# Two modulated transformer layers: causal then full attention, each with feed-forward

A Trainium2 kernel in Tile, and a series of changes to it. Each change is traced through the code, then its result is given.

The kernel keeps all 2048 tokens of `x`, the column operand `colT` and the values `v` in SBUF and works in four chunks of 512 tokens per layer. For each chunk, `normed` produces a transposed, modulated activation, the projections fill `colT`, `v` and `r1`, and `attend` adds the attention output to `x` before `feed_forward` adds its own; layer 1 fills all of `colT` and `v` first. Inside `attend`, `maxima` finds row maxima for one group of four heads and folds them into `r2`, while `products` runs the exponentials and the value matmuls of the preceding group, interleaved through two generators. Matmul results go through three two-bank PSUM slots of tag `"s"` and two one-bank slots of tag `"av"`; `wm`, `e`, `aT` and `hidden` share the slots of tag `"p"`. Dependencies between tile accesses, and the release of a slot after all accessors of its tile, order the engines.

## The inputs

The reference program's inputs, by name, type and shape:

~~~text
L0_attn_x: float32 [1, 2048, 256]
L0_attn_q_w: float32 [256, 256]
L0_attn_q_b: float32 [256]
L0_attn_k_w: float32 [256, 256]
L0_attn_k_b: float32 [256]
L0_attn_v_w: float32 [256, 256]
L0_attn_v_b: float32 [256]
L0_attn_o_w: float32 [256, 256]
L0_attn_o_b: float32 [256]
L0_ffn_gate_w: float32 [704, 256]
L0_ffn_up_w: float32 [704, 256]
L0_ffn_down_w: float32 [256, 704]
L0_ffn_gate_s: float32 [704]
L0_ffn_up_s: float32 [704]
L0_ffn_down_s: float32 [256]
L0_c: float32 [1, 256]
L0_wmod: float32 [256, 1536]
L1_attn_wq: float32 [256, 256]
L1_attn_bq: float32 [256]
L1_attn_wk: float32 [256, 256]
L1_attn_bk: float32 [256]
L1_attn_wv: float32 [256, 256]
L1_attn_bv: float32 [256]
L1_attn_wo: float32 [256, 256]
L1_attn_bo: float32 [256]
L1_ffn_gate_w: float32 [8, 256]
L1_ffn_shared_wg: float32 [352, 256]
L1_ffn_shared_wu: float32 [352, 256]
L1_ffn_shared_wd: float32 [256, 352]
L1_ffn_exp_wg: float32 [8, 176, 256]
L1_ffn_exp_wu: float32 [8, 176, 256]
L1_ffn_exp_wd: float32 [8, 256, 176]
L1_c: float32 [1, 256]
L1_wmod: float32 [256, 1536]
~~~

## The kernel

This version passes the check below.

~~~python
from contextlib import ExitStack
from itertools import zip_longest
import numpy as np
import concourse.bass as bass
import concourse.tile as tile
from concourse import mybir
from concourse._compat import with_exitstack
F32 = mybir.dt.float32
AF = mybir.ActivationFunctionType
ALU = mybir.AluOpType
AX = mybir.AxisListType
PSUM = bass.MemoryType.PSUM
P = 128
T = 2048
D = 256
H = 16
HD = 16
SLOT = 32
AUG = 18
NG = 4
CH = 512
NCH = T // CH
TPC = CH // P
FF0 = 704
NE = 8
FFE = 176
FFS = 352
FF1 = NE * FFE + FFS
EPS = 1e-5
BIG = float(2.0**100)
SCALES = (HD**-0.5, D**-0.5)
def _chunks(n):
    return [(f, min(P, n - f * P)) for f in range((n + P - 1) // P)]
@with_exitstack
def kernel_body(ctx: ExitStack, tc: tile.TileContext, a: dict, out: bass.AP):
    nc = tc.nc
    const = ctx.enter_context(tc.tile_pool(name="const", bufs=1))
    keep = ctx.enter_context(tc.tile_pool(name="keep", bufs=1))
    wpool = ctx.enter_context(tc.tile_pool(name="w", bufs=1))
    hpool = ctx.enter_context(tc.tile_pool(name="h", bufs=4))
    apool = ctx.enter_context(tc.tile_pool(name="attn", bufs=1))
    r2pool = ctx.enter_context(tc.tile_pool(name="r2", bufs=2))
    ppool = ctx.enter_context(tc.tile_pool(name="p", bufs=4))
    tmp = ctx.enter_context(tc.tile_pool(name="tmp", bufs=2))
    small = ctx.enter_context(tc.tile_pool(name="small", bufs=2))
    ps = ctx.enter_context(tc.tile_pool(name="ps", bufs=3, space=PSUM))
    pav = ctx.enter_context(tc.tile_pool(name="pav", bufs=2, space=PSUM))
    def pst():
        t = ps.tile([P, 2, CH], F32, tag="s", name="s")
        return t
    x = keep.tile([P, T // P, D], F32, name="x")
    xin = a["x"].rearrange("(t p) d -> p t d", p=P)
    xout = out.rearrange("b (t p) d -> p (b t) d", p=P)
    def load(name, shape, eng=None, src=None):
        t = const.tile(shape, F32, name=name)
        (eng or nc.sync).dma_start(out=t, in_=a[name] if src is None else src)
        return t
    cT = [load(f"c{l}", [P, 2]) for l in range(2)]
    ident = load("ident", [P, P])
    nc.sync.dma_start(out=x[:, 0:TPC, :], in_=xin[:, 0:TPC, :])
    wm = {}
    def load_mod(l, third):
        t = ppool.tile([P, 2, CH], F32, tag="p", name="wm")
        nc.sync.dma_start(
            out=t,
            in_=a[f"wmod{l}"][:, third * CH : (third + 1) * CH].rearrange("(k p) f -> p k f", p=P),
        )
        wm[l, third] = t
    for third in range(3):
        load_mod(0, third)
    mask_r = load("mask_r", [P, P], nc.gpsimd)
    mask_c = load("mask_c", [P, P], nc.gpsimd)
    cbias = load("cbias", [P, 16], nc.gpsimd)
    jsel = load("jsel", [1, P], nc.gpsimd)
    jrow = load("jrow", [1, CH], nc.gpsimd)
    tri = load("tri", [P, NE, NE], nc.gpsimd)
    sel = load("sel", [P, 3, P], nc.gpsimd)
    rb = [load(f"rb{l}", [P, NG], nc.gpsimd) for l in range(2)]
    cb = [load(f"cb{l}", [P, NCH, NG], nc.gpsimd) for l in range(2)]
    gs = load("gs", [P, 6], nc.gpsimd)
    us = load("us", [P, 6], nc.gpsimd)
    half = const.tile([P, TPC], F32, name="half")
    nc.gpsimd.memset(half, -0.5)
    rs = const.tile([P, TPC, 4, SLOT], F32, name="rs")
    nc.gpsimd.memset(rs, 0.0)
    nc.gpsimd.memset(rs[:, :, :, 17:18], -1.0)
    wtok = const.tile([P, TPC, 4, SLOT], F32, name="wtok")
    nc.gpsimd.memset(wtok, 0.0)
    colT = keep.tile([P, NG, T], F32, name="colT")
    v = keep.tile([P, T // P, H * SLOT], F32, name="v")
    nc.gpsimd.memset(v, 1.0)
    wts = {}
    def load_attn_weights(l, eng):
        for n, w in (("wr", H * SLOT), ("wc", H * SLOT), ("wv", D), ("wo", D)):
            t = wpool.tile([P, 2, w], F32, tag=n, name=n)
            eng.dma_start(out=t, in_=a[f"{n}{l}"].rearrange("(k p) f -> p k f", p=P))
            wts[n] = t
        for n in ("vb", "ob"):
            t = wpool.tile([P, D], F32, tag=n, name=n)
            eng.dma_start(out=t, in_=a[f"{n}{l}"].partition_broadcast(P))
            wts[n] = t
        ga = gates[l, 0]
        nc.gpsimd.tensor_tensor(wts["wo"], wts["wo"], ga.unsqueeze(1).to_broadcast([P, 2, D]), ALU.mult)
        nc.gpsimd.tensor_tensor(wts["ob"], wts["ob"], ga, ALU.mult)
    def load_ffn_weights(l, eng):
        ff = (FF0, FF1)[l]
        n = ff // P
        rest = ff - n * P
        for name in ("wg", "wu"):
            t = wpool.tile([P, 2, ff], F32, tag=name, name=name)
            eng.dma_start(out=t, in_=a[f"{name}{l}"].rearrange("(k p) f -> p k f", p=P))
            wts[name] = t
        wd = wpool.tile([P, n + 1, D], F32, tag="wd", name="wd")
        src = a[f"wd{l}"]
        eng.dma_start(out=wd[:, 0:n, :], in_=src[0 : n * P, :].rearrange("(f p) d -> p f d", p=P))
        eng.dma_start(out=wd[:rest, n, :], in_=src[n * P : ff, :])
        wts["wd"] = wd
        gb = gates[l, 1]
        if l == 0:
            ds = wpool.tile([P, D], F32, tag="ds", name="ds")
            eng.dma_start(out=ds, in_=a["ds"].partition_broadcast(P))
            nc.gpsimd.tensor_tensor(ds, ds, gb, ALU.mult)
            gb = ds
        else:
            gw = wpool.tile([P, 2, NE], F32, tag="gw", name="gw")
            eng.dma_start(out=gw, in_=a["gw"].rearrange("(k p) e -> p k e", p=P))
            wts["gw"] = gw
        nc.gpsimd.tensor_tensor(
            wd[:, 0:n, :], wd[:, 0:n, :], gb.unsqueeze(1).to_broadcast([P, n, D]), ALU.mult
        )
        nc.gpsimd.tensor_tensor(wd[:rest, n, :], wd[:rest, n, :], gb[:rest, :], ALU.mult)
    mod, gates = {}, {}
    for l in range(2):
        sc = small.tile([P, 2], F32, tag="sc", name="sc")
        nc.scalar.activation(sc, cT[l], AF.Silu)
        scb = tmp.tile([P, 2, P], F32, tag="x1", name="scb")
        nc.vector.tensor_copy(scb, sc.unsqueeze(2).to_broadcast([P, 2, P]))
        if l == 1:
            for third in range(3):
                load_mod(1, third)
        m = const.tile([P, 4, 2], F32, name=f"mod{l}")
        cols = pst()
        for third, start, n in ((0, 0, 4), (1, 256, 2), (2, 0, 2)):
            w = wm[l, third]
            at = {0: 0, 1: 4, 2: 6}[third]
            for i in range(n):
                for k in range(2):
                    nc.tensor.matmul(
                        cols[:, 0, at + i : at + i + 1],
                        w[:, k, start + i * P : start + (i + 1) * P],
                        sc[:, k : k + 1],
                        start=(k == 0),
                        stop=(k == 1),
                    )
        nc.vector.tensor_copy(m.rearrange("p a b -> p (a b)"), cols[:, 0, 0:8])
        for i in (1, 3):
            nc.vector.tensor_scalar(m[:, i, :], m[:, i, :], 1.0, None, ALU.add)
        mod[l] = m
        rows = pst()
        for i, (third, start) in enumerate(((1, 0), (2, 256))):
            w = wm[l, third]
            for k in range(2):
                nc.tensor.matmul(
                    rows[:, i, 0:D], scb[:, k, :], w[:, k, start : start + D], start=(k == 0), stop=(k == 1)
                )
        for i in range(2):
            g = const.tile([P, D], F32, name=f"gate{l}{i}")
            sign = tmp.tile([P, D], F32, tag="x1", name="sign")
            mag = tmp.tile([P, D], F32, tag="x1", name="mag")
            nc.vector.tensor_scalar(sign, rows[:, i, 0:D], 0.0, 2.0, ALU.is_ge, ALU.mult)
            nc.vector.tensor_scalar(sign, sign, -1.0, None, ALU.add)
            nc.vector.tensor_tensor(mag, rows[:, i, 0:D], sign, ALU.mult)
            nc.vector.scalar_tensor_tensor(g, mag, 0.25, sign, ALU.max, ALU.mult)
            gates[l, i] = g
    load_attn_weights(0, nc.gpsimd)
    for c in range(1, NCH):
        nc.sync.dma_start(out=x[:, c * TPC : (c + 1) * TPC, :], in_=xin[:, c * TPC : (c + 1) * TPC, :])
    load_ffn_weights(0, nc.sync)
    def normed(l, c, which):
        st = small.tile([P, TPC, 6], F32, tag="st", name="st")
        mv = small.tile([P, TPC, 2], F32, tag="mv", name="mv")
        rstd = small.tile([P, TPC], F32, tag="rstd", name="rstd")
        for t in range(TPC):
            nc.vector.bn_stats(st[:, t, :], x[:, c * TPC + t, :])
        for t in range(TPC):
            nc.vector.bn_aggr(mv[:, t, :], st[:, t, :])
        nc.gpsimd.tensor_scalar(rstd, mv[:, :, 1], EPS, None, ALU.add)
        nc.gpsimd.tensor_tensor(rstd, rstd, half, ALU.pow)
        s = pst()
        for t in range(TPC):
            xn = tmp.tile([P, D], F32, tag="x1", name="xn")
            nc.vector.tensor_scalar(
                xn, x[:, c * TPC + t, :], mv[:, t, 0:1], rstd[:, t : t + 1], ALU.subtract, ALU.mult
            )
            for k in range(2):
                nc.tensor.transpose(s[:, k, t * P : (t + 1) * P], xn[:, k * P : (k + 1) * P], ident)
        hT = hpool.tile([P, 2, CH], F32, tag="hT", name="hT")
        m = mod[l]
        for k in range(2):
            nc.scalar.activation(
                hT[:, k, :],
                s[:, k, :],
                AF.Identity,
                bias=m[:, 2 * which, k : k + 1],
                scale=m[:, 2 * which + 1, k : k + 1],
            )
        return hT
    def project_cols(l, c, hT):
        tok = slice(c * CH, (c + 1) * CH)
        for gg in range(NG // 2):
            s = pst()
            for i in range(2):
                g = 2 * gg + i
                for k in range(2):
                    nc.tensor.matmul(
                        s[:, i, :],
                        wts["wc"][:, k, g * P : (g + 1) * P],
                        hT[:, k, :],
                        start=(k == 0),
                        stop=(k == 1 and l == 1),
                    )
                if l == 0:
                    nc.tensor.matmul(s[:, i, :], jsel, jrow, start=False, stop=True)
                nc.scalar.activation(
                    colT[:, g, tok], s[:, i, :], AF.Identity, bias=cb[l][:, c, g : g + 1], scale=1.0
                )
        for tt in range(TPC // 2):
            s = pst()
            for i in range(2):
                t = 2 * tt + i
                for k in range(2):
                    nc.tensor.matmul(
                        s[:, i, 0:D],
                        hT[:, k, t * P : (t + 1) * P],
                        wts["wv"][:, k, :],
                        start=(k == 0),
                        stop=(k == 1),
                    )
                nc.vector.tensor_tensor(
                    v[:, c * TPC + t, :].rearrange("p (h s) -> p h s", s=SLOT)[:, :, 0:HD],
                    s[:, i, 0:D].rearrange("p (h d) -> p h d", d=HD),
                    wts["vb"].rearrange("p (h d) -> p h d", d=HD),
                    ALU.add,
                )
    def project_rows(l, c, hT):
        r1 = apool.tile([P, NG, CH], F32, tag="r1", name="r1")
        for gg in range(NG // 2):
            s = pst()
            for i in range(2):
                g = 2 * gg + i
                for k in range(2):
                    nc.tensor.matmul(
                        s[:, i, :],
                        wts["wr"][:, k, g * P : (g + 1) * P],
                        hT[:, k, :],
                        start=(k == 0),
                        stop=(k == 1),
                    )
                nc.vector.tensor_scalar(
                    r1[:, g, :], s[:, i, :], rb[l][:, g : g + 1], SCALES[l], ALU.add, ALU.mult
                )
        return r1
    def slot(h):
        return slice(SLOT * h, SLOT * h + AUG)
    def attend(l, c, r1):
        causal = l == 0
        njc = c + 1 if causal else NCH
        nj = TPC * njc
        attn = apool.tile([P, TPC, D], F32, tag="attn", name="attn")
        def maxima(g, r2s):
            mx = small.tile([P, TPC, 4, NCH], F32, tag="mx", name="mx")
            for t in range(TPC):
                for jc in range(njc):
                    diag = causal and jc == c
                    w = P * (t + 1) if diag else CH
                    pair = [pst(), pst()]
                    for h in range(4):
                        nc.tensor.matmul(
                            pair[h // 2][:, h % 2, 0:w],
                            r1[slot(h), g, t * P : (t + 1) * P],
                            colT[slot(h), g, jc * CH : jc * CH + w],
                            start=True,
                            stop=not diag,
                        )
                    if diag:
                        for h in range(4):
                            nc.tensor.matmul(
                                pair[h // 2][:, h % 2, w - P : w], ident, mask_r, start=False, stop=True
                            )
                    for i in range(2):
                        nc.vector.tensor_reduce(
                            mx[:, t, 2 * i : 2 * i + 2, jc], pair[i][:, :, 0:w], AX.X, ALU.max
                        )
                    yield
            neg = small.tile([P, TPC, 4], F32, tag="neg", name="neg")
            nc.vector.tensor_reduce(neg, mx[:, :, :, 0:njc], AX.X, ALU.max, negate=True)
            nc.vector.tensor_scalar(
                rs[:, :, :, 16], neg, float(CH * c + CH // 2 - T // 2) if causal else 0.0, None, ALU.add
            )
            s = pst()
            for t in range(TPC):
                nc.tensor.transpose(
                    s[:, 0, t * P : (t + 1) * P], rs[:, t, :, :].rearrange("p h s -> p (h s)"), ident
                )
            r2 = r2pool.tile([P, CH], F32, tag="r2", name="r2")
            nc.vector.tensor_tensor(r2, s[:, 0, :], r1[:, g, :], ALU.add)
            r2s[g] = r2
        def products(g, r2s):
            r2 = r2s[g]
            av = pav.tile([P, CH], F32, tag="av", name="av")
            def scores(bj):
                off = max(0, P * (bj - TPC * c)) if causal else 0
                diag = causal and bj >= TPC * c
                pair = [pst(), pst()]
                for h in range(4):
                    nc.tensor.matmul(
                        pair[h // 2][:, h % 2, off:CH],
                        colT[slot(h), g, bj * P : (bj + 1) * P],
                        r2[slot(h), off:CH],
                        start=True,
                        stop=not diag,
                    )
                if diag:
                    for h in range(4):
                        nc.tensor.matmul(
                            pair[h // 2][:, h % 2, off : off + P], ident, mask_c, start=False, stop=True
                        )
                es = []
                for i in range(2):
                    e = ppool.tile([P, 2, CH], F32, tag="p", name="e")
                    k = bj - TPC * c + 12
                    nc.scalar.activation(
                        e[:, :, off:CH],
                        pair[i][:, :, off:CH],
                        AF.Exp,
                        bias=cbias[:, k : k + 1] if causal else 0.0,
                    )
                    es.append(e)
                return off, es
            def values(bj, off, es):
                for h in range(4):
                    nc.tensor.matmul(
                        av[SLOT * h : SLOT * (h + 1), off:CH],
                        v[:, bj, (4 * g + h) * SLOT : (4 * g + h + 1) * SLOT],
                        es[h // 2][:, h % 2, off:CH],
                        start=(bj == 0),
                        stop=(bj == nj - 1),
                    )
            ready = scores(0)
            for bj in range(nj):
                following = scores(bj + 1) if bj + 1 < nj else None
                values(bj, *ready)
                ready = following
                yield
            avs = tmp.tile([P, CH], F32, tag="avs", name="avs")
            nc.scalar.copy(avs, av)
            s = pst()
            for t in range(TPC):
                nc.tensor.transpose(s[:, 0, t * P : (t + 1) * P], avs[:, t * P : (t + 1) * P], ident)
            sv = s[:, 0, :].rearrange("p (t h s) -> p t h s", t=TPC, h=4)
            rec = small.tile([P, TPC, 4], F32, tag="rec", name="rec")
            nc.vector.reciprocal(rec, sv[:, :, :, HD])
            nc.vector.tensor_tensor(
                attn[:, :, g * 64 : (g + 1) * 64].rearrange("p t (h d) -> p t h d", d=HD),
                sv[:, :, :, 0:HD],
                rec.unsqueeze(3).to_broadcast([P, TPC, 4, HD]),
                ALU.mult,
            )
        r2s = {}
        for g in range(NG + 1):
            running = [products(g - 1, r2s)] if g else []
            if g < NG:
                running.append(maxima(g, r2s))
            for _ in zip_longest(*running):
                pass
        s = pst()
        for k in range(2):
            for t in range(TPC):
                nc.tensor.transpose(s[:, k, t * P : (t + 1) * P], attn[:, t, k * P : (k + 1) * P], ident)
        aT = ppool.tile([P, 2, CH], F32, tag="p", name="aT")
        nc.scalar.copy(aT, s)
        y = pst()
        for t in range(TPC):
            for k in range(2):
                nc.tensor.matmul(
                    y[:, t // 2, (t % 2) * D : (t % 2 + 1) * D],
                    aT[:, k, t * P : (t + 1) * P],
                    wts["wo"][:, k, :],
                    start=(k == 0),
                    stop=(k == 1),
                )
        xc = x[:, c * TPC : (c + 1) * TPC, :]
        nc.gpsimd.tensor_tensor(xc, xc, wts["ob"].unsqueeze(1).to_broadcast([P, TPC, D]), ALU.add)
        add_to_x(c, y)
    def add_to_x(c, y):
        xf = x[:, c * TPC : (c + 1) * TPC, :].rearrange("p t d -> p (t d)")
        nc.vector.tensor_tensor(xf, y.rearrange("p b n -> p (b n)"), xf, ALU.add)
    def route(hT):
        s = pst()
        for t in range(TPC):
            for k in range(2):
                nc.tensor.matmul(
                    s[:, 0, t * NE : (t + 1) * NE],
                    hT[:, k, t * P : (t + 1) * P],
                    wts["gw"][:, k, :],
                    start=(k == 0),
                    stop=(k == 1),
                )
        sg = small.tile([P, TPC, NE], F32, tag="sg", name="sg")
        sgf = sg.rearrange("p t e -> p (t e)")
        nc.scalar.activation(sgf, s[:, 0, 0 : TPC * NE], AF.Exp, scale=-1.0)
        nc.vector.tensor_scalar(sgf, sgf, 1.0, None, ALU.add)
        nc.vector.reciprocal(sgf, sgf)
        other = sg.unsqueeze(2).to_broadcast([P, TPC, NE, NE])
        own = sg.unsqueeze(3).to_broadcast([P, TPC, NE, NE])
        gt = tmp.tile([P, TPC, NE, NE], F32, tag="x1", name="gt")
        eq = tmp.tile([P, TPC, NE, NE], F32, tag="x1", name="eq")
        nc.vector.tensor_tensor(gt, other, own, ALU.is_gt)
        nc.vector.tensor_tensor(eq, other, own, ALU.is_equal)
        nc.vector.tensor_tensor(eq, eq, tri.unsqueeze(1).to_broadcast([P, TPC, NE, NE]), ALU.mult)
        nc.vector.tensor_tensor(gt, gt, eq, ALU.add)
        rank = small.tile([P, TPC, NE], F32, tag="rank", name="rank")
        nc.vector.tensor_reduce(rank, gt, AX.X, ALU.add)
        w = small.tile([P, TPC, NE], F32, tag="tw", name="tw")
        nc.vector.scalar_tensor_tensor(
            w.rearrange("p t e -> p (t e)"), rank.rearrange("p t e -> p (t e)"), 1.5, sgf, ALU.is_lt, ALU.mult
        )
        tot = small.tile([P, TPC], F32, tag="tot", name="tot")
        nc.vector.tensor_reduce(tot, w, AX.X, ALU.add)
        nc.vector.tensor_scalar(tot, tot, 1e-20, None, ALU.add)
        nc.vector.reciprocal(tot, tot)
        nc.vector.tensor_tensor(w, w, tot.unsqueeze(2).to_broadcast([P, TPC, NE]), ALU.mult)
        for b in range(4):
            nc.gpsimd.tensor_scalar(wtok[:, :, b, 0:NE], w, 2.5, None, ALU.mult)
        s = pst()
        for t in range(TPC):
            nc.tensor.transpose(
                s[:, 0, t * P : (t + 1) * P], wtok[:, t, :, :].rearrange("p b s -> p (b s)"), ident
            )
        wT = tmp.tile([P, CH], F32, tag="avs", name="wT")
        nc.vector.tensor_copy(wT, s[:, 0, :])
        return wT
    def feed_forward(l, c, hT):
        chunks = _chunks((FF0, FF1)[l])
        routed = NE * FFE // P
        wT = route(hT) if l == 1 else None
        y = pst()
        hidden = None
        for f, m in chunks:
            s = pst()
            for i, name in enumerate(("wg", "wu")):
                for k in range(2):
                    nc.tensor.matmul(
                        s[:m, i, :],
                        wts[name][:, k, f * P : f * P + m],
                        hT[:, k, :],
                        start=(k == 0),
                        stop=(k == 1),
                    )
            if f % 2 == 0:
                hidden = ppool.tile([P, 2, CH], F32, tag="p", name="hidden")
            hf = hidden[:m, f % 2, :]
            if l == 0:
                nc.scalar.activation(hf, s[:m, 0, :], AF.Silu, scale=gs[:m, f : f + 1])
                nc.vector.scalar_tensor_tensor(hf, s[:m, 1, :], us[:m, f : f + 1], hf, ALU.mult, ALU.mult)
            else:
                nc.scalar.activation(hf, s[:m, 0, :], AF.Silu)
                nc.vector.tensor_tensor(hf, s[:m, 1, :], hf, ALU.mult)
                if f < routed:
                    b = SLOT * (f % 4)
                    wb = pav.tile([P, CH], F32, tag="av", name="wb")
                    nc.tensor.matmul(
                        wb, sel[b : b + NE, f // 4, :], wT[b : b + NE, :], start=True, stop=True
                    )
                    nc.vector.tensor_tensor(hf, wb, hf, ALU.mult)
            for t in range(TPC):
                nc.tensor.matmul(
                    y[:, t // 2, (t % 2) * D : (t % 2 + 1) * D],
                    hidden[:m, f % 2, t * P : (t + 1) * P],
                    wts["wd"][:m, f, :],
                    start=(f == 0 and t % 2 == 0),
                    stop=(f == len(chunks) - 1),
                    skip_group_check=True,
                )
        add_to_x(c, y)
    for c in range(NCH):
        hT = normed(0, c, 0)
        project_cols(0, c, hT)
        attend(0, c, project_rows(0, c, hT))
        feed_forward(0, c, normed(0, c, 1))
    load_attn_weights(1, nc.sync)
    load_ffn_weights(1, nc.sync)
    hTs = []
    for c in range(NCH):
        hTs.append(normed(1, c, 0))
        project_cols(1, c, hTs[c])
    for c in range(NCH):
        attend(1, c, project_rows(1, c, hTs[c]))
        feed_forward(1, c, normed(1, c, 1))
        tiles = slice(c * TPC, (c + 1) * TPC)
        nc.sync.dma_start(out=xout[:, tiles, :], in_=x[:, tiles, :])
def _slots(w):
    out = np.zeros((D, H, SLOT), np.float32)
    out[:, :, :HD] = w.reshape(D, H, HD)
    return out.reshape(D, H * SLOT)
def _slot_bias(b, **rows):
    out = np.zeros((H, SLOT), np.float32)
    out[:, :HD] = b.reshape(H, HD)
    for row, value in rows.items():
        out[:, int(row[1:])] = value
    return np.ascontiguousarray(out.reshape(NG, P).T)
def _columns(b, n):
    out = np.zeros(n * P, np.float32)
    out[: b.shape[0]] = b
    return np.ascontiguousarray(out.reshape(n, P).T)
def _constants():
    p = np.arange(P)
    jsel = np.zeros((1, P), np.float32)
    jsel[0, 17::SLOT] = 1.0
    sel = np.zeros((P, 3, P), np.float32)
    for f in range(NE * FFE // P):
        for i in range(P):
            sel[SLOT * (f % 4) + (f * P + i) // FFE, f // 4, i] = 1.0
    e = np.arange(NE)
    return {
        "ident": np.eye(P, dtype=np.float32),
        "mask_r": np.where(p[None, :] > p[:, None], -BIG, 0.0).astype(np.float32),
        "mask_c": np.where(p[:, None] > p[None, :], -BIG, 0.0).astype(np.float32),
        "cbias": (p[:, None] + P * (np.arange(16)[None, :] - 12) - CH // 2).astype(np.float32),
        "jrow": np.arange(CH).astype(np.float32)[None, :],
        "jsel": jsel,
        "tri": np.tile((e[None, :] < e[:, None]).astype(np.float32)[None], (P, 1, 1)),
        "sel": sel,
    }
def _laid_out(i):
    i = {k: np.asarray(v) for k, v in i.items()}
    d = {"x": i["L0_attn_x"].reshape(T, D)}
    for l in range(2):
        d[f"c{l}"] = i[f"L{l}_c"].reshape(2, P).T
        d[f"wmod{l}"] = i[f"L{l}_wmod"]
    d["wr0"], d["wc0"] = _slots(i["L0_attn_k_w"].T), _slots(i["L0_attn_q_w"].T)
    d["wr1"], d["wc1"] = _slots(i["L1_attn_wq"]), _slots(i["L1_attn_wk"])
    d["rb0"] = _slot_bias(i["L0_attn_k_b"], r17=1.0 / SCALES[0])
    d["cb0"] = np.stack(
        [_slot_bias(i["L0_attn_q_b"], r16=1.0, r17=CH * c - T // 2) for c in range(NCH)], axis=1
    )
    d["rb1"] = _slot_bias(i["L1_attn_bq"])
    d["cb1"] = np.stack([_slot_bias(i["L1_attn_bk"], r16=1.0)] * NCH, axis=1)
    d["wv0"], d["wo0"] = i["L0_attn_v_w"].T, i["L0_attn_o_w"].T
    d["wv1"], d["wo1"] = i["L1_attn_wv"], i["L1_attn_wo"]
    d["vb0"], d["ob0"] = i["L0_attn_v_b"], i["L0_attn_o_b"]
    d["vb1"], d["ob1"] = i["L1_attn_bv"], i["L1_attn_bo"]
    d["wg0"], d["wu0"], d["wd0"] = i["L0_ffn_gate_w"].T, i["L0_ffn_up_w"].T, i["L0_ffn_down_w"].T
    d["gs"], d["us"] = _columns(i["L0_ffn_gate_s"], 6), _columns(i["L0_ffn_up_s"], 6)
    d["ds"] = i["L0_ffn_down_s"]
    d["gw"] = i["L1_ffn_gate_w"].T
    for name, n in (("wg1", "wg"), ("wu1", "wu")):
        experts = i[f"L1_ffn_exp_{n}"].reshape(NE * FFE, D)
        d[name] = np.concatenate([experts, i[f"L1_ffn_shared_{n}"]]).T
    experts = i["L1_ffn_exp_wd"].transpose(0, 2, 1).reshape(NE * FFE, D)
    d["wd1"] = np.concatenate([experts, i["L1_ffn_shared_wd"].T])
    d.update(_constants())
    return {k: np.ascontiguousarray(v) for k, v in d.items()}
def kernel(**inputs):
    import concourse.bacc as bacc
    from concourse.bass_utils import run_bass_kernel_spmd
    nc = bacc.Bacc("TRN2", target_bir_lowering=False, num_devices=1)
    arrays, args = {}, {}
    for name, v in _laid_out(inputs).items():
        arrays[f"in_{name}_dram"] = v
        args[name] = nc.dram_tensor(
            f"in_{name}_dram", v.shape, mybir.dt.from_np(v.dtype), kind="ExternalInput"
        ).ap()
    out = nc.dram_tensor("out_0_dram", (1, T, D), F32, kind="ExternalOutput").ap()
    with tile.TileContext(nc) as tc:
        kernel_body(tc, args, out)
    r = run_bass_kernel_spmd(nc, [arrays], core_ids=[0])
    return r.results[0]["out_0_dram"]
~~~

## The check

Each version is built for the chip and then run in the instruction-level simulator with its race detector on. The run must end, and the outputs must be finite and agree with the reference within bounds. A version can fail by a data race (a PSUM bank conflict among them), a semaphore race, a deadlock, NaN or inf, wrong values, a read of memory that it has not written, or a refusal by the build. The simulator fills memory that was never written with NaN and refuses most reads of bytes that still belong to an earlier tile. Tile gives a tile its slot at its first write; tiles of one tag take their slots in the order in which the code first writes them, while other ready work may be reordered; a deadlock over slots is found when the kernel is built.

## Change 1, to the kernel above

~~~diff
--- before.py
+++ after.py
@@ -1,5 +1,4 @@
 from contextlib import ExitStack
-from itertools import zip_longest
 import numpy as np
 import concourse.bass as bass
 import concourse.tile as tile
@@ -40,7 +39,7 @@
     hpool = ctx.enter_context(tc.tile_pool(name="h", bufs=4))
     apool = ctx.enter_context(tc.tile_pool(name="attn", bufs=1))
     r2pool = ctx.enter_context(tc.tile_pool(name="r2", bufs=2))
-    ppool = ctx.enter_context(tc.tile_pool(name="p", bufs=4))
+    ppool = ctx.enter_context(tc.tile_pool(name="p", bufs=3))
     tmp = ctx.enter_context(tc.tile_pool(name="tmp", bufs=2))
     small = ctx.enter_context(tc.tile_pool(name="small", bufs=2))
     ps = ctx.enter_context(tc.tile_pool(name="ps", bufs=3, space=PSUM))
@@ -267,7 +266,7 @@
         njc = c + 1 if causal else NCH
         nj = TPC * njc
         attn = apool.tile([P, TPC, D], F32, tag="attn", name="attn")
-        def maxima(g, r2s):
+        for g in range(NG):
             mx = small.tile([P, TPC, 4, NCH], F32, tag="mx", name="mx")
             for t in range(TPC):
                 for jc in range(njc):
@@ -291,7 +290,6 @@
                         nc.vector.tensor_reduce(
                             mx[:, t, 2 * i : 2 * i + 2, jc], pair[i][:, :, 0:w], AX.X, ALU.max
                         )
-                    yield
             neg = small.tile([P, TPC, 4], F32, tag="neg", name="neg")
             nc.vector.tensor_reduce(neg, mx[:, :, :, 0:njc], AX.X, ALU.max, negate=True)
             nc.vector.tensor_scalar(
@@ -304,9 +302,6 @@
                 )
             r2 = r2pool.tile([P, CH], F32, tag="r2", name="r2")
             nc.vector.tensor_tensor(r2, s[:, 0, :], r1[:, g, :], ALU.add)
-            r2s[g] = r2
-        def products(g, r2s):
-            r2 = r2s[g]
             av = pav.tile([P, CH], F32, tag="av", name="av")
             def scores(bj):
                 off = max(0, P * (bj - TPC * c)) if causal else 0
@@ -346,12 +341,8 @@
                         start=(bj == 0),
                         stop=(bj == nj - 1),
                     )
-            ready = scores(0)
             for bj in range(nj):
-                following = scores(bj + 1) if bj + 1 < nj else None
-                values(bj, *ready)
-                ready = following
-                yield
+                values(bj, *scores(bj))
             avs = tmp.tile([P, CH], F32, tag="avs", name="avs")
             nc.scalar.copy(avs, av)
             s = pst()
@@ -366,13 +357,6 @@
                 rec.unsqueeze(3).to_broadcast([P, TPC, 4, HD]),
                 ALU.mult,
             )
-        r2s = {}
-        for g in range(NG + 1):
-            running = [products(g - 1, r2s)] if g else []
-            if g < NG:
-                running.append(maxima(g, r2s))
-            for _ in zip_longest(*running):
-                pass
         s = pst()
         for k in range(2):
             for t in range(TPC):
~~~

The change unrolls the generators `maxima` and `products` into one sequential loop over `g` in `attend`, calls `values` directly on each `scores(bj)`, and cuts `ppool` from four buffers to three. Two things are to be checked: whether every tag `"p"` tile finds one of three slots once its earlier readers finish, and whether `scores` and `values` use their own group's `r2`, `av` and `g`.

Tag `"p"` is written by `wm`, `e`, `aT` and `hidden`. `load_mod(1, third)` stands after layer 0's `cols` and `rows` matmuls, so its three loads wait for readers already emitted. In `values(bj, *scores(bj))` two `e` tiles are written and all four value matmuls follow before the next `scores` call. That call's first `e` takes the third slot, and its second waits for the h = 0 and h = 1 matmuls, which are earlier in the code. `aT` is read by eight `wo` matmuls before the first `hidden`, and each `hidden` by its `wd` matmuls before the next. No tile waits for a reader that stands behind it, so three slots carry the sequence.

`scores` and `values` are defined inside `for g in range(NG)` and look up `g`, `r2` and `av` when they are called. Both calls fall in the same iteration, after `r2` and `av` are assigned, and instructions are emitted at the call. Each group therefore uses its own tiles. No `yield` and no use of `zip_longest` remains, so calling `attend` runs its body through `add_to_x(c, y)`.

Verdict: it passes the check.

Result: the version passed the check.

## Change 2, on top of change 1

~~~diff
--- before.py
+++ after.py
@@ -361,7 +361,7 @@
         for k in range(2):
             for t in range(TPC):
                 nc.tensor.transpose(s[:, k, t * P : (t + 1) * P], attn[:, t, k * P : (k + 1) * P], ident)
-        aT = ppool.tile([P, 2, CH], F32, tag="p", name="aT")
+        aT = apool.tile([P, 2, CH], F32, tag="aT", name="aT")
         nc.scalar.copy(aT, s)
         y = pst()
         for t in range(TPC):
~~~

The change allocates `aT` from `apool`, under its own tag `"aT"` with one buffer, instead of from `ppool` under tag `"p"`. Two things are to be checked: whether the `wo` matmuls of one `attend` call finish reading `aT` before the next call's `nc.scalar.copy` overwrites it, and whether all SBUF pools, with the added `aT` slot, fit within a partition.

Each of the eight `attend` calls makes one `aT`, written by `nc.scalar.copy(aT, s)` and read by eight `wo` matmuls, four `t` times two `k`. The single slot is released after all accessors of its tile, so the next call's copy waits for those eight. The matmuls need `aT`, `wts["wo"]` and a tag `"s"` slot for `y`, all supplied by work that stands before the next copy. The wait orders the reuse and closes no circle.

`apool` now holds `r1` 8, `attn` 4 and `aT` 4, which is 16 KiB. The others are about 14.22 for `const`, 80 for `keep`, 56.56 for `w`, 16 for `h`, 4 for `r2`, 12 for three `"p"` buffers, 6 for `tmp` and 1.94 for `small`. The sum is 206.72 KiB. The Trainium skill's page "SBUF — State Buffer" gives about 208 KiB usable per partition, so the pools fit. The `"p"` tiles that remain, `wm`, `e` and `hidden`, each have their readers in the code before the third tile after them.

Verdict: it passes the check.

Result: the version passed the check.

## Change 3, to the kernel above

~~~diff
--- before.py
+++ after.py
@@ -377,7 +377,7 @@
         for k in range(2):
             for t in range(TPC):
                 nc.tensor.transpose(s[:, k, t * P : (t + 1) * P], attn[:, t, k * P : (k + 1) * P], ident)
-        aT = ppool.tile([P, 2, CH], F32, tag="p", name="aT")
+        aT = apool.tile([P, 2, CH], F32, tag="aT", name="aT")
         nc.scalar.copy(aT, s)
         y = pst()
         for t in range(TPC):
~~~

The change allocates `aT` from `apool`, under its own single-buffer tag `"aT"`, and leaves `ppool` at four buffers. Two things are to be checked: whether the SBUF pools together, including the new `aT` slot, fit in the usable bytes of a partition, and whether each chunk's `wo` matmuls finish reading `aT` before the next chunk's `nc.scalar.copy` writes it.

`aT` is `[P, 2, CH]` in fp32, 4 KiB per partition. It gets its own slot in `apool`, which now holds `r1` 8, `attn` 4 and `aT` 4, or 16 KiB. Moving it out of tag `"p"` saves nothing there, because `ppool` still reserves four slots of 4 KiB for `wm`, `e` and `hidden`. In the order in which the pools are opened, `const` takes about 14.22 KiB, `keep` 80, `w` 56.56, `h` 16, `attn` 16, `r2` 4 and `p` 16, together 202.78.

The Trainium skill's page "SBUF — State Buffer" puts the usable part of a partition at about 208 KiB, which leaves about 5.2. The next pool is `tmp`: tag `"x1"` needs 1 KiB and `"avs"` 2 KiB, and `bufs=2` makes that 6 KiB. It does not fit, and `small` would need 1.94 more after it.

The reuse of `aT` is ordered, since each copy waits for the eight `wo` matmuls that read the tile before it. That order never comes into play, because the build stops when it places `tmp`.

Verdict: the build refuses it.

Result: the version was refused by the build.

~~~text
ValueError: Not enough space for pool "tmp" with 6 kb per partition, max_allocated=0 in MemoryType.SB. There was 5.0625 kb per partition left
  Pool allocated at kernel.py:44
  line 576, in kernel: kernel_body(tc, args, out)
~~~
